# Convolution phase: full-width input and output products, with high and low parts of the magnitude stacked over the partitions

A Trainium2 kernel in raw Bass, reviewed for correctness before it was run.

## The reference

~~~python
import numpy as np
import jax
import jax.numpy as jnp
def _softmax(x, axis=-1):
    return jax.nn.softmax(x, axis=axis)
def _gelu(x):
    return jax.nn.gelu(x, approximate=True)
def _silu(x):
    return jax.nn.silu(x)
def _sigmoid(x):
    return jax.nn.sigmoid(x)
def _layernorm(x, axis=-1, eps=1e-05):
    m = jnp.mean(x, axis=axis, keepdims=True)
    v = jnp.var(x, axis=axis, keepdims=True)
    return (x - m) / jnp.sqrt(v + eps)
def _scatter_add(tgt, idx, src, axis=0):
    return tgt.at[idx].add(src)
def _segment_sum(src, seg, n):
    return jax.ops.segment_sum(src, seg, n)
kernel_name = 'mk_conv_attn_hybrid_d2_conv_nhwc768_r4_b21587'
def setup_inputs(seed: int=0):
    np.random.seed(seed)
    _w = jnp.asarray
    def _rec_inputs():
        import jax
        import jax.numpy as jnp
        _gk = jax.random.key(seed)
        x = -4.65e-05 + 0.9999 * jax.random.normal(jax.random.fold_in(_gk, 1), (16, 16, 16, 192), jnp.float32)
        return x
    x = _rec_inputs()
    def _L0_conv_setup():
        import jax, jax.numpy as jnp
        import numpy as np
        RATE = 0.25
        def _low_mask(w, h):
            line = int((w * h * RATE) ** 0.5 // 2)
            m = np.zeros((w, h), dtype=np.float32)
            m[w // 2 - line:w // 2 + line, h // 2 - line:h // 2 + line] = 1.0
            return jnp.asarray(m)
        def fft_low(x):
            xb = jnp.transpose(x, (0, 3, 2, 1))
            w, h = (xb.shape[-2], xb.shape[-1])
            mask = _low_mask(w, h)
            fft = jnp.fft.fftshift(jnp.fft.fft2(xb, norm='forward'), axes=(-2, -1))
            fft = fft * mask
            inv = jnp.fft.ifft2(jnp.fft.ifftshift(fft, axes=(-2, -1)), norm='forward').real
            inv = jnp.abs(inv)
            return jnp.transpose(inv, (0, 3, 2, 1))
        key = jax.random.key(seed)
        k_x, k_w1, k_b1, k_w2, k_b2 = jax.random.split(key, 5)
        B, H, W, C = (16, 16, 16, 192)
        Dh = int(C * 0.25)
        s1 = 1.0 / np.sqrt(C)
        s2 = 1.0 / np.sqrt(Dh)
        return {'x': jax.random.normal(k_x, (B, H, W, C), dtype=jnp.float32), 'W1': jax.random.uniform(k_w1, (Dh, C), jnp.float32, -s1, s1), 'b1': jax.random.uniform(k_b1, (Dh,), jnp.float32, -s1, s1), 'W2': jax.random.uniform(k_w2, (C, Dh), jnp.float32, -s2, s2), 'b2': jax.random.uniform(k_b2, (C,), jnp.float32, -s2, s2)}
    _L0_conv_all = _L0_conv_setup()
    _L0_conv_in = {k: v for k, v in _L0_conv_all.items() if k in ('W1', 'b1', 'W2', 'b2')}
    del _L0_conv_all
    def _L1_attn_setup():
        import jax, jax.numpy as jnp
        import numpy as np
        B, S, H_DIM = (8, 2048, 192)
        N_HEADS = 12
        HEAD_DIM = H_DIM // N_HEADS
        def rotate_half(x):
            x1, x2 = jnp.split(x, 2, axis=-1)
            return jnp.concatenate((-x2, x1), axis=-1)
        def rotary_emb(seq_len, dim, dtype):
            inv_freq = 1.0 / 10000.0 ** (jnp.arange(0, dim, 2, dtype=jnp.float32) / dim)
            seq = jnp.arange(seq_len, dtype=jnp.float32)
            freqs = jnp.einsum('i,j->ij', seq, inv_freq)
            emb = jnp.concatenate((freqs, freqs), axis=-1)
            return emb[None, :, None, :].astype(dtype)
        key = jax.random.key(seed)
        ks = jax.random.split(key, 7)
        sq = 1.0 / np.sqrt(H_DIM)
        return {'x': jax.random.normal(ks[0], (B, S, H_DIM), dtype=jnp.float32), 'Wq': jax.random.normal(ks[1], (H_DIM, H_DIM), dtype=jnp.float32) * sq, 'bq': jax.random.normal(ks[2], (H_DIM,), dtype=jnp.float32) * 0.02, 'Wk': jax.random.normal(ks[3], (H_DIM, HEAD_DIM), dtype=jnp.float32) * sq, 'bk': jax.random.normal(ks[4], (HEAD_DIM,), dtype=jnp.float32) * 0.02, 'Wv': jax.random.normal(ks[5], (H_DIM, HEAD_DIM), dtype=jnp.float32) * sq, 'bv': jax.random.normal(ks[6], (HEAD_DIM,), dtype=jnp.float32) * 0.02}
    _L1_attn_all = _L1_attn_setup()
    _L1_attn_in = {k: v for k, v in _L1_attn_all.items() if k in ('Wq', 'bq', 'Wk', 'bk', 'Wv', 'bv')}
    del _L1_attn_all
    def _L1_ffn_setup():
        import jax, jax.numpy as jnp
        import numpy as np
        K = 2
        key = jax.random.key(seed)
        ks = jax.random.split(key, 5)
        B, T, D, E, H = (2, 512, 192, 8, 384)
        x = jax.random.normal(ks[0], (B, T, D), dtype=jnp.float32)
        gate_w = jax.random.normal(ks[1], (E, D), dtype=jnp.float32) * (1.0 / np.sqrt(D))
        gate_bank = jax.random.normal(ks[2], (E, D, H), dtype=jnp.float32) * (1.0 / np.sqrt(D))
        up_bank = jax.random.normal(ks[3], (E, D, H), dtype=jnp.float32) * (1.0 / np.sqrt(D))
        down_bank = jax.random.normal(ks[4], (E, H, D), dtype=jnp.float32) * (1.0 / np.sqrt(H))
        return {'x': x, 'gate_w': gate_w, 'gate_bank': gate_bank, 'up_bank': up_bank, 'down_bank': down_bank}
    _L1_ffn_all = _L1_ffn_setup()
    _L1_ffn_in = {k: v for k, v in _L1_ffn_all.items() if k in ('gate_w', 'gate_bank', 'up_bank', 'down_bank')}
    del _L1_ffn_all
    return {'x': x, 'L0_conv_W1': _L0_conv_in['W1'], 'L0_conv_b1': _L0_conv_in['b1'], 'L0_conv_W2': _L0_conv_in['W2'], 'L0_conv_b2': _L0_conv_in['b2'], 'L1_attn_Wq': _L1_attn_in['Wq'], 'L1_attn_bq': _L1_attn_in['bq'], 'L1_attn_Wk': _L1_attn_in['Wk'], 'L1_attn_bk': _L1_attn_in['bk'], 'L1_attn_Wv': _L1_attn_in['Wv'], 'L1_attn_bv': _L1_attn_in['bv'], 'L1_ffn_gate_w': _L1_ffn_in['gate_w'], 'L1_ffn_gate_bank': _L1_ffn_in['gate_bank'], 'L1_ffn_up_bank': _L1_ffn_in['up_bank'], 'L1_ffn_down_bank': _L1_ffn_in['down_bank']}
def reference(x, L0_conv_W1, L0_conv_b1, L0_conv_W2, L0_conv_b2, L1_attn_Wq, L1_attn_bq, L1_attn_Wk, L1_attn_bk, L1_attn_Wv, L1_attn_bv, L1_ffn_gate_w, L1_ffn_gate_bank, L1_ffn_up_bank, L1_ffn_down_bank):
    import jax
    import jax.numpy as jnp
    def _L0_conv_ref(x, W1, b1, W2, b2):
        import jax, jax.numpy as jnp
        import numpy as np
        RATE = 0.25
        def _low_mask(w, h):
            line = int((w * h * RATE) ** 0.5 // 2)
            m = np.zeros((w, h), dtype=np.float32)
            m[w // 2 - line:w // 2 + line, h // 2 - line:h // 2 + line] = 1.0
            return jnp.asarray(m)
        def fft_low(x):
            xb = jnp.transpose(x, (0, 3, 2, 1))
            w, h = (xb.shape[-2], xb.shape[-1])
            mask = _low_mask(w, h)
            fft = jnp.fft.fftshift(jnp.fft.fft2(xb, norm='forward'), axes=(-2, -1))
            fft = fft * mask
            inv = jnp.fft.ifft2(jnp.fft.ifftshift(fft, axes=(-2, -1)), norm='forward').real
            inv = jnp.abs(inv)
            return jnp.transpose(inv, (0, 3, 2, 1))
        xs = jnp.einsum('bhwc,dc->bhwd', x, W1) + b1
        xs = jax.nn.gelu(xs, approximate=False)
        xs = fft_low(xs)
        xs = jnp.einsum('bhwd,cd->bhwc', xs, W2) + b2
        return x + xs
    def _L1_attn_ref(x, Wq, bq, Wk, bk, Wv, bv):
        import jax, jax.numpy as jnp
        import numpy as np
        B, S, H_DIM = (8, 2048, 192)
        N_HEADS = 12
        HEAD_DIM = H_DIM // N_HEADS
        def rotate_half(x):
            x1, x2 = jnp.split(x, 2, axis=-1)
            return jnp.concatenate((-x2, x1), axis=-1)
        def rotary_emb(seq_len, dim, dtype):
            inv_freq = 1.0 / 10000.0 ** (jnp.arange(0, dim, 2, dtype=jnp.float32) / dim)
            seq = jnp.arange(seq_len, dtype=jnp.float32)
            freqs = jnp.einsum('i,j->ij', seq, inv_freq)
            emb = jnp.concatenate((freqs, freqs), axis=-1)
            return emb[None, :, None, :].astype(dtype)
        b, s, _ = x.shape
        q = (x @ Wq + bq).reshape(b, s, N_HEADS, HEAD_DIM)
        k = (x @ Wk + bk).reshape(b, s, 1, HEAD_DIM)
        v = (x @ Wv + bv).reshape(b, s, 1, HEAD_DIM)
        k = jnp.broadcast_to(k, (b, s, N_HEADS, HEAD_DIM))
        v = jnp.broadcast_to(v, (b, s, N_HEADS, HEAD_DIM))
        pos = rotary_emb(s, HEAD_DIM, x.dtype)
        cos, sin = (jnp.cos(pos), jnp.sin(pos))
        q = q * cos + rotate_half(q) * sin
        k = k * cos + rotate_half(k) * sin
        scale = HEAD_DIM ** (-0.5)
        attn = jnp.einsum('bsid,bsjd->bsij', q, k) * scale
        attn = jax.nn.softmax(attn, axis=-1)
        out = jnp.einsum('bsij,bsjd->bsid', attn, v)
        return out.reshape(b, s, N_HEADS * HEAD_DIM)
    def _L1_ffn_ref(x, gate_w, gate_bank, up_bank, down_bank):
        import jax, jax.numpy as jnp
        import numpy as np
        K = 2
        logits = jnp.einsum('btd,ed->bte', x, gate_w)
        probs = jax.nn.softmax(logits, axis=-1)
        selected_probs, selected_idx = jax.lax.top_k(probs, K)
        selected_probs = selected_probs / (jnp.sum(selected_probs, axis=-1, keepdims=True) + 1e-08)
        a = jnp.einsum('btd,edh->bteh', x, gate_bank)
        u = jnp.einsum('btd,edh->bteh', x, up_bank)
        h = jax.nn.silu(a) * u
        y_all = jnp.einsum('bteh,ehd->bted', h, down_bank)
        y_sel = jnp.take_along_axis(y_all, selected_idx[..., None], axis=2)
        y = jnp.sum(y_sel * selected_probs[..., None], axis=2)
        return y
    def _gn(v, G=32, eps=1e-05):
        B_, H_, W_, C_ = v.shape
        g = v.reshape(B_, H_, W_, G, C_ // G)
        m = jnp.mean(g, axis=(1, 2, 4), keepdims=True)
        s = jnp.var(g, axis=(1, 2, 4), keepdims=True)
        return ((g - m) / jnp.sqrt(s + eps)).reshape(v.shape)
    def _ln_c(v, eps=1e-06):
        m = jnp.mean(v, axis=-1, keepdims=True)
        s = jnp.var(v, axis=-1, keepdims=True)
        return (v - m) / jnp.sqrt(s + eps)
    def _ln_t(v, eps=1e-05):
        m = jnp.mean(v, axis=-1, keepdims=True)
        s = jnp.var(v, axis=-1, keepdims=True)
        return (v - m) / jnp.sqrt(s + eps)
    def _to_tokens(v):
        B_, H_, W_, C_ = v.shape
        return v.reshape(B_, H_ * W_, C_)
    def _from_tokens(t, like):
        return t.reshape(like.shape)
    x = _L0_conv_ref(x, L0_conv_W1, L0_conv_b1, L0_conv_W2, L0_conv_b2)
    t = _to_tokens(x)
    t = t + _L1_attn_ref(_ln_t(t), L1_attn_Wq, L1_attn_bq, L1_attn_Wk, L1_attn_bk, L1_attn_Wv, L1_attn_bv)
    t = t + _L1_ffn_ref(_ln_t(t), L1_ffn_gate_w, L1_ffn_gate_bank, L1_ffn_up_bank, L1_ffn_down_bank)
    x = _from_tokens(t, x)
    return x
_drawn_inputs = setup_inputs
def setup_inputs(seed=0):
    import zlib
    import numpy as np
    out = dict(_drawn_inputs(seed))
    spreads = {}
    factors = {}
    for name, (base, spread) in spreads.items():
        noise = np.random.default_rng([zlib.crc32(name.encode()), seed]).standard_normal(out[name].shape)
        drawn = base * np.exp(spread * noise) if base else spread * noise
        out[name] = jnp.asarray(drawn.astype(out[name].dtype))
    for name, factor in factors.items():
        out[name] = (out[name] * factor).astype(out[name].dtype)
    return out
~~~

## The kernel before

This version passed the check below.

Parts that the change does not touch are left out, as marked.

~~~python
from contextlib import ExitStack
import concourse.bass as bass
from concourse import mybir
F32 = mybir.dt.float32
F32R = mybir.dt.float32r
I32 = mybir.dt.int32
ALU = mybir.AluOpType
ACT = mybir.ActivationFunctionType
AX = mybir.AxisListType
P = 128
IMAGES, SIDE, C = 16, 16, 192
SEQ = SIDE * SIDE
TOKENS = IMAGES * SEQ
DH = 48
DP = 64
CB = C - P
HEADS, HD = 12, 16
QW = C + 3 * HD
KC, VC = C, C + 2 * HD
EXPERTS, HID = 8, 384
TILES = TOKENS // P
QT = 4
QUADS = TILES // QT
HT, HR = 2, 4
LAG = 3
LAG_OUT = LAG + 1
RING = 2
XR = 12
AHEAD = XR - 2
YR = 4
PADS = 4
TILES_MAX = -(-(2 * TOKENS // P + EXPERTS - 1) // XR) * XR
GC = C + CB
ROW = GC + 8
EPS = 1e-5
SCALE = HD ** -0.5
# ... lines 37 to 49 left out
def program(nc, x, xT, w1, w2, lowpass, wqkv, cos, sin, gate, wgu, down, tri, ident, iotas, ytab, out):
    rows = nc.dram_tensor("rows", [TOKENS + P, ROW], F32)
    x_tiles = x.rearrange("(t p) c -> p t c", p=P)
    row_tiles = rows[0:TOKENS, :].rearrange("(t p) c -> p t c", p=P)
    with ExitStack() as whole:
        def keep(name, shape, dt=F32):
            return whole.enter_context(nc.sbuf_tensor(name, shape, dt))
# ... lines 57 to 67 left out
        lg = keep("lg", [P, TILES, EXPERTS])
        wqa, wqb = keep("wqa", [P, QW]), keep("wqb", [CB + 1, QW])
        ga, gb = keep("ga", [P, EXPERTS]), keep("gb", [CB, EXPERTS])
        cos_t, sin_t = keep("cos_t", [P, QT, 24]), keep("sin_t", [P, QT, 24])
        tables = [(dst[:, 2 * h:2 * h + 2, :], src.rearrange("(h p) d -> p h d", p=P))
                  for dst, src in ((cos_t, cos), (sin_t, sin)) for h in range(2)]
        later = [(wqa[:], wqkv[0:P, :]), (wqb[:], wqkv[P:C + 1, :]), (ga[:], gate[0:P, :]),
                 (gb[:], gate[P:C, :])] + tables
        conv_phase(nc, xs, shift, rstd, x_tiles, xT, w1, w2, lowpass, wgu, wa_hi, wa_lo, wb_hi, wb_lo, ytab, eye, ident,
                   later)
        attention_phase(nc, xs, shift, rstd, eye, wqa, wqb, cos_t, sin_t, ga, gb, rows, row_tiles, down, wd, lg, out)
        routing_phase(nc, lg, tri, iotas, row_tiles, idx_map, tile_exp, switch)
        expert_phase(nc, eye, rows, out, wa_hi, wa_lo, wb_hi, wb_lo, wd, idx_map, tile_exp, switch)
class Scope:
    def __init__(self, nc, stack, phase):
        self.nc, self.stack, self.phase = nc, stack, phase
    def sb(self, name, shape, dt=F32):
        return self.stack.enter_context(self.nc.sbuf_tensor(f"{self.phase}_{name}", shape, dt))
    def ps(self, name, shape):
        return self.stack.enter_context(self.nc.psum_tensor(f"{self.phase}_{name}", shape, F32))
    def sem(self, name):
        return self.stack.enter_context(self.nc.semaphore(f"{self.phase}_{name}"))
def conv_phase(nc, xs, shift, rstd, x_tiles, xT, w1, w2, lowpass, wgu, wa_hi, wa_lo, wb_hi, wb_lo, ytab, eye, ident,
               later):
    with ExitStack() as stack:
        a = Scope(nc, stack, "conv")
        w1a, w1b = a.sb("w1a", [P, DH]), a.sb("w1b", [CB + 1, DH])
        w2s = a.sb("w2s", [P, C])
        lp = a.sb("lp", [P, 2, SEQ])
        y_bias = a.sb("y_bias", [P, 1])
        xta, xtb = a.sb("xta", [P, RING, QT * P]), a.sb("xtb", [CB + 1, RING, QT * P])
        g = a.sb("g", [P, RING, 2, 2, DP])
        g_hi, g_lo = a.sb("g_hi", [P, RING, 2, 2, DP], F32R), a.sb("g_lo", [P, RING, 2, 2, DP], F32R)
        yt = a.sb("yt", [P, RING, SEQ])
        yt_hi, yt_lo = a.sb("yt_hi", [P, RING, SEQ], F32R), a.sb("yt_lo", [P, RING, SEQ], F32R)
        lp_hi, lp_lo = a.sb("lp_hi", [P, 2, SEQ], F32R), a.sb("lp_lo", [P, 2, SEQ], F32R)
        w2_hi, w2_lo = a.sb("w2_hi", [P, C], F32R), a.sb("w2_lo", [P, C], F32R)
        stage = a.sb("stage", [P, RING, 2, 2 * HID])
        stats, mv = a.sb("stats", [P, RING, QT, 6]), a.sb("mv", [P, RING, QT, 2])
        vtmp, half = a.sb("vtmp", [P, RING, QT]), a.sb("half", [P, 1])
        minus = a.sb("minus", [P, RING, QT])
        ps_w1, ps_f = a.ps("ps_w1", [P, RING, 512]), a.ps("ps_f", [P, RING, 512])
        ps_c = a.ps("ps_c", [P, RING, 2, 512])
        consts_in = a.sem("consts_in")
        xt_in = [a.sem(f"xt_in{s}") for s in range(RING)]
        x_in = [a.sem(f"x_in{s}") for s in range(RING)]
        stage_in = [a.sem(f"stage_in{s}") for s in range(RING)]
        filled = a.sem("filled")
        bias_row = a.sem("bias_row")
        w1_done, fft_done, w2_done = a.sem("w1_done"), a.sem("fft_done"), a.sem("w2_done")
        gelu_done, abs_done, hi_done = a.sem("gelu_done"), a.sem("abs_done"), a.sem("hi_done")
        added, stats_done, mv_done = a.sem("added"), a.sem("stats_done"), a.sem("mv_done")
        lo_done, eps_done, pow_done = a.sem("lo_done"), a.sem("eps_done"), a.sem("pow_done")
        mean_done, dev_done = a.sem("mean_done"), a.sem("dev_done")
        w1_in, later_in = a.sem("w1_in"), a.sem("later_in")
        const_hi_done, const_lo_done, lob_done = (a.sem(n) for n in ("const_hi_done", "const_lo_done", "lob_done"))
        g_lo_done, yt_lo_done = a.sem("g_lo_done"), a.sem("yt_lo_done")
        g_made = a.sem("g_made")
        pool_turn, dve_turn = a.sem("pool_turn"), a.sem("dve_turn")
        with nc.Block() as block:
            @block.sync
            def _(sp):
                sp.dma_start(w1a[:], w1[0:P, :]).then_inc(w1_in, 16)
                sp.dma_start(w1b[:], w1[P:C + 1, :]).then_inc(w1_in, 16)
                def load(i, s):
                    q = quad(i, s)
                    sp.wait_ge(w1_done, freed(q))
                    sp.dma_start(xta[:, s, :], xT[0:P, bass.ts(q, QT * P)]).then_inc(xt_in[s], 16)
                    sp.dma_start(xtb[0:CB, s, :], xT[P:C, bass.ts(q, QT * P)]).then_inc(xt_in[s], 16)
                def load_rows(i, s):
                    at = bass.ts(quad(i, s), QT)
                    sp.dma_start(xs[:, at, :], x_tiles[:, at, :]).then_inc(x_in[s], 16)
                def load_weights(i, s):
                    q = quad(i, s)
                    sp.wait_ge(lo_done, freed(q))
                    sp.wait_ge(lob_done, freed(q))
                    sp.dma_start(stage[:, s, 0], wgu[0:P, q, :]).then_inc(stage_in[s], 16)
                    for k in range(2):
                        sp.dma_start(stage[k * CB:(k + 1) * CB, s, 1], wgu[P:C, q, :]).then_inc(stage_in[s], 16)
                load(0, 0)
                load(0, 1)
                sp.dma_start(lp[:], lowpass.rearrange("(h p) s -> p h s", p=P)).then_inc(consts_in, 16)
                sp.dma_start(w2s[0:DH + 1, :], w2).then_inc(consts_in, 16)
                sp.dma_start(w2s[DP:DP + DH + 1, :], w2).then_inc(consts_in, 16)
                sp.dma_start(y_bias[:], ytab).then_inc(consts_in, 16)
                sp.dma_start(eye[:], ident).then_inc(consts_in, 16)
                load_rows(0, 0)
                load_rows(0, 1)
                load_weights(0, 0)
                with sp.Fori(1, QUADS // RING) as i:
                    for s in range(RING):
                        load(i, s)
                        load_rows(i, s)
                        load_weights(*turned(i, s - 1))
                load_weights(QUADS // RING - 1, 1)
                for dst, src in later:
                    sp.dma_start(dst, src).then_inc(later_in, 16)
                sp.wait_ge(later_in, 16 * len(later))
            @block.tensor
            def _(pe):
                pe.sem_inc(w1_done, RING)
                pe.sem_inc(fft_done, RING)
                pe.sem_inc(w2_done, RING)
                pe.wait_ge(w1_in, 2 * 16)
                pe.wait_ge(bias_row, 1)
                def in_product(i, s):
                    q = quad(i, s)
                    pe.wait_ge(xt_in[s], 32 * i + 32)
                    pe.wait_ge(gelu_done, freed(q))
                    for t in range(QT):
                        at = ps_w1[:, s, t * DH:(t + 1) * DH]
                        nc.tensor.matmul(at, xta[:, s, bass.ts(t, P)], w1a[:], start=True, stop=False)
                        last = nc.tensor.matmul(at, xtb[:, s, bass.ts(t, P)], w1b[:], start=False, stop=True)
                    last.then_inc(w1_done, 1)
                def lowpass_product(i, s):
                    q = quad(i, s)
                    pe.wait_ge(g_lo_done, made(q))
                    pe.wait_ge(abs_done, freed(q))
                    for h in range(2):
                        hi, lo = (v[:, s, h].rearrange("p m d -> p (m d)") for v in (g_hi, g_lo))
                        nc.tensor.matmul(ps_f[:, s, 0:SEQ], hi, lp_hi[:, h, :], start=(h == 0), stop=False)
                        nc.tensor.matmul(ps_f[:, s, 0:SEQ], hi, lp_lo[:, h, :], start=False, stop=False)
                        last = nc.tensor.matmul(ps_f[:, s, 0:SEQ], lo, lp_hi[:, h, :], start=False, stop=(h == 1))
                    last.then_inc(fft_done, 1)
                def out_product(i, s):
                    q = quad(i, s)
                    pe.wait_ge(yt_lo_done, made(q))
                    pe.wait_ge(added, freed(q))
                    for m in range(2):
                        k = slice(DP * m, DP * m + DH + 1)
                        for h in range(2):
                            at = ps_c[:, s, m, h * C:(h + 1) * C]
                            hi, lo = yt_hi[k, s, bass.ts(h, P)], yt_lo[k, s, bass.ts(h, P)]
                            nc.tensor.matmul(at, hi, w2_hi[k, :], start=True, stop=False)
                            nc.tensor.matmul(at, hi, w2_lo[k, :], start=False, stop=False)
                            last = nc.tensor.matmul(at, lo, w2_hi[k, :], start=False, stop=True)
                    last.then_inc(w2_done, 1)
                in_product(0, 0)
                in_product(0, 1)
                pe.wait_ge(const_lo_done, 1)
                lowpass_product(0, 0)
                with pe.Fori(1, QUADS // RING) as i:
                    in_product(i, 0)
                    lowpass_product(i - 1, 1)
                    out_product(i - 1, 0)
                    in_product(i, 1)
                    lowpass_product(i, 0)
                    out_product(i - 1, 1)
                last = QUADS // RING - 1
                lowpass_product(last, 1)
                out_product(last, 0)
                out_product(last, 1)
            @block.scalar
            def _(act):
                act.sem_inc(gelu_done, RING)
                act.sem_inc(abs_done, RING)
                act.sem_inc(hi_done, RING)
                act.wait_ge(consts_in, 5 * 16)
                act.wait_ge(filled, 2)
                nc.scalar.activation(lp_hi[:], lp[:], ACT.Copy)
                for k in (0, DP):
                    b = slice(k, k + DH + 1)
                    ins = nc.scalar.activation(w2_hi[b, :], w2s[b, :], ACT.Copy)
                ins.then_inc(const_hi_done, 1)
                def gelu(i, s):
                    q = quad(i, s)
                    act.wait_ge(w1_done, made(q))
                    act.wait_ge(fft_done, freed(q))
                    act.wait_ge(g_lo_done, freed(q))
                    nc.scalar.activation(g[:, s].rearrange("p h m d -> p m h d")[:, :, :, 0:DH],
                                         ps_w1[:, s, 0:QT * DH].rearrange("p (m h d) -> p m h d", m=2, h=2),
                                         ACT.Gelu).then_inc(g_made, 1)
                    act.wait_ge(g_made, q + 1)
                    nc.scalar.activation(g_hi[:, s], g[:, s], ACT.Copy).then_inc(gelu_done, 1)
                def magnitude(i, s):
                    q = quad(i, s)
                    act.wait_ge(fft_done, made(q))
                    act.wait_ge(w2_done, freed(q))
                    act.wait_ge(yt_lo_done, freed(q))
                    for dst in (yt, yt_hi):
                        ins = nc.scalar.activation(dst[:, s, :], ps_f[:, s, 0:SEQ], ACT.Abs, bias=y_bias[:, 0:1])
                    ins.then_inc(abs_done, 1)
                def split(i, s):
                    act.wait_ge(stage_in[s], 48 * i + 48)
                    nc.scalar.activation(wa_hi[:, quad(i, s), :], stage[:, s, 0], ACT.Copy)
                    nc.scalar.activation(wb_hi[:, quad(i, s), :], stage[:, s, 1], ACT.Copy).then_inc(hi_done, 1)
                gelu(0, 0)
                gelu(0, 1)
                magnitude(0, 0)
                split(0, 0)
                with act.Fori(1, QUADS // RING) as i:
                    gelu(i, 0)
                    magnitude(i - 1, 1)
                    split(i - 1, 1)
                    gelu(i, 1)
                    magnitude(i, 0)
                    split(i, 0)
                last = QUADS // RING - 1
                magnitude(last, 1)
                split(last, 1)
            @block.gpsimd
            def _(pool):
# ... lines 270 to 277 left out
                def split(i, s):
                    q = quad(i, s)
                    pool.wait_ge(hi_done, made(q))
                    pool.sem_inc(pool_turn, 1)
                    nc.gpsimd.tensor_tensor(wa_lo[:, q, :], stage[:, s, 0], wa_hi[:, q, :].bitcast(F32),
                                            ALU.subtract).then_inc(lo_done, 1)
                def deviation(i, s):
                    row_deviation(nc, pool, quad(i, s), s, mv, vtmp, minus, half, shift, rstd, mv_done, eps_done,
                                  pow_done, mean_done, dev_done, pool_turn)
                split(0, 0)
                with pool.Fori(1, QUADS // RING) as i:
                    split(i - 1, 1)
                    deviation(i - 1, 0)
                    split(i, 0)
                    deviation(i - 1, 1)
                last = QUADS // RING - 1
                split(last, 1)
                deviation(last, 0)
                deviation(last, 1)
            @block.vector
            def _(dve):
                nc.vector.memset(xtb[CB:CB + 1, :, :], 1.0).then_inc(bias_row, 1)
                dve.sem_inc(added, RING)
                dve.sem_inc(g_lo_done, RING)
                dve.sem_inc(yt_lo_done, RING)
                dve.sem_inc(lob_done, RING)
                dve.sem_inc(stats_done, RING)
                dve.sem_inc(mv_done, RING)
                def finish(i, s):
                    q = quad(i, s)
                    dve.wait_ge(x_in[s], 16 * i + 16)
                    dve.wait_ge(w2_done, made(q))
                    for m in range(2):
                        at = xs[:, bass.ts(2 * q + m, 2), :]
                        ins = nc.vector.tensor_tensor(
                            at, ps_c[:, s, m, 0:2 * C].rearrange("p (h c) -> p h c", h=2), at, ALU.add)
                    ins.then_inc(added, 1)
                    row_statistics(nc, dve, q, s, xs, stats, mv, added, stats_done, mv_done, pow_done, mean_done, dve_turn)
                dve.wait_ge(const_hi_done, 1)
                nc.vector.tensor_tensor(lp_lo[:], lp[:], lp_hi[:].bitcast(F32), ALU.subtract)
                for k in (0, DP):
                    b = slice(k, k + DH + 1)
                    ins = nc.vector.tensor_tensor(w2_lo[b, :], w2s[b, :], w2_hi[b, :].bitcast(F32), ALU.subtract)
                ins.then_inc(const_lo_done, 1)
                def g_low(i, s):
                    q = quad(i, s)
                    dve.wait_ge(gelu_done, made(q))
                    dve.wait_ge(fft_done, freed(q))
                    nc.vector.tensor_tensor(g_lo[:, s], g[:, s], g_hi[:, s].bitcast(F32),
                                            ALU.subtract).then_inc(g_lo_done, 1)
                def yt_low(i, s):
                    q = quad(i, s)
                    dve.wait_ge(abs_done, made(q))
                    dve.wait_ge(w2_done, freed(q))
                    nc.vector.tensor_tensor(yt_lo[:, s], yt[:, s], yt_hi[:, s].bitcast(F32),
                                            ALU.subtract).then_inc(yt_lo_done, 1)
                def split(i, s):
                    q = quad(i, s)
                    dve.wait_ge(hi_done, made(q))
                    nc.vector.tensor_tensor(wb_lo[:, q, :], stage[:, s, 1], wb_hi[:, q, :].bitcast(F32),
                                            ALU.subtract).then_inc(lob_done, 1)
                g_low(0, 0)
                g_low(0, 1)
                yt_low(0, 0)
                split(0, 0)
                with dve.Fori(1, QUADS // RING) as i:
                    g_low(i, 0)
                    yt_low(i - 1, 1)
                    finish(i - 1, 0)
                    split(i - 1, 1)
                    g_low(i, 1)
                    yt_low(i, 0)
                    finish(i - 1, 1)
                    split(i, 0)
                last = QUADS // RING - 1
                yt_low(last, 1)
                finish(last, 0)
# ... lines 355 to 369 left out
def row_deviation(nc, pool, q, s, mv, vtmp, minus, half, shift, rstd, mv_done, eps_done, pow_done, mean_done,
# ... lines 371 to 382 left out
    nc.gpsimd.tensor_tensor(shift[:, bass.ts(q, QT)], minus[:, s, :], rstd[:, bass.ts(q, QT)],
                            ALU.mult).then_inc(dev_done, 1)
def normalise(nc, q, xs, shift, rstd, dst):
    for t in range(QT):
        at = QT * q + t
        ins = nc.vector.tensor_scalar(dst[:, t, :], xs[:, at, :], rstd[:, bass.ds(at, 1)],
                                      shift[:, bass.ds(at, 1)], ALU.mult, ALU.add)
    return ins
def normalise_on_scalar(nc, q, xs, shift, rstd, dst):
    for t in range(QT):
        at = QT * q + t
        ins = nc.scalar.activation(dst[:, t, :], xs[:, at, :], ACT.Identity, bias=shift[:, bass.ds(at, 1)],
                                   scale=rstd[:, bass.ds(at, 1)])
    return ins
def transposes(nc, src, eye, bank_a, bank_b):
    for t in range(QT):
        nc.tensor.transpose(bank_a[:, bass.ts(t, P)], src[:, t, 0:P], eye[:])
        ins = nc.tensor.transpose(bank_b[0:CB, bass.ts(t, P)], src[:, t, P:C], eye[:])
    return ins
def attention_phase(nc, xs, shift, rstd, eye, wqa, wqb, cos_t, sin_t, ga, gb, rows, row_tiles, down, wd, lg, out):
    with ExitStack() as stack:
        a = Scope(nc, stack, "attn")
        xn, xr = a.sb("xn", [P, RING, QT, C]), a.sb("xr", [P, RING, QT, C])
        xa, xb = a.sb("xa", [P, RING, QT * P]), a.sb("xb", [CB + 1, RING, QT * P])
        ra, rb = a.sb("ra", [P, QT * P]), a.sb("rb", [CB, QT * P])
        qkv = a.sb("qkv", [P, RING, QT, QW])
        ka, kb, kr = a.sb("ka", [P, QT, 24]), a.sb("kb", [P, QT, 24]), a.sb("kr", [P, QT, 24])
# ... lines 410 to 418 left out
        zero = a.sb("zero", [P, ROW])
        ps_a, ps_b = a.ps("ps_a", [P, 512]), a.ps("ps_b", [CB, 512])
        ps_ra, ps_rb = a.ps("ps_ra", [P, 512]), a.ps("ps_rb", [CB, 512])
        ps_q = a.ps("ps_q", [P, RING, 2, 512])
        ps_lg = slice(2 * QW, 2 * QW + QT * EXPERTS)
        stored, filled, bias_row = a.sem("stored"), a.sem("filled"), a.sem("bias_row")
        stage_in = [a.sem(f"stage_in{s}") for s in range(RING)]
# ... lines 426 to 440 left out
        with nc.Block() as block:
# ... lines 442 to 475 left out
            def _(pe):
# ... lines 477 to 485 left out
                def turn_route(i, s):
# ... lines 487 to 489 left out
                    transposes(nc, xr[:, s], eye, ps_ra, ps_rb).then_inc(rtr_done, 1)
                def products(i, s, project=True, route=True):
                    q = quad(i, s)
                    pe.wait_ge(cp_done, freed(q))
                    if project:
                        pe.wait_ge(ev_done, made(q))
                        for t in range(QT):
                            at = ps_q[:, s, t // 2, (t % 2) * QW:(t % 2 + 1) * QW]
                            nc.tensor.matmul(at, xa[:, s, bass.ts(t, P)], wqa[:], start=True, stop=False)
                            ins = nc.tensor.matmul(at, xb[:, s, bass.ts(t, P)], wqb[:], start=False, stop=True)
                    if route:
                        pe.wait_ge(rev_done, made(q - LAG_OUT))
                        for t in range(QT):
                            at = ps_q[:, s, 0, ps_lg.start + t * EXPERTS:ps_lg.start + (t + 1) * EXPERTS]
                            nc.tensor.matmul(at, ra[:, bass.ts(t, P)], ga[:], start=True, stop=False)
                            ins = nc.tensor.matmul(at, rb[:, bass.ts(t, P)], gb[:], start=False, stop=True)
                    ins.then_inc(qkv_done, 1)
                turn(0, 0)
# ... lines 508 to 514 left out
            def _(act):
# ... lines 516 to 521 left out
                def out_of_psum(i, s):
                    q = quad(i, s)
                    act.wait_ge(tr_done, made(q))
                    act.wait_ge(qkv_done, freed(q))
                    nc.scalar.activation(xa[:, s, :], ps_a[:], ACT.Copy)
                    nc.scalar.activation(xb[0:CB, s, :], ps_b[:], ACT.Copy).then_inc(ev_done, 1)
                def route_out_of_psum(i, s):
                    q = quad(i, s)
                    act.wait_ge(rtr_done, made(q))
                    nc.scalar.activation(ra[:], ps_ra[:], ACT.Copy)
                    nc.scalar.activation(rb[:], ps_rb[:], ACT.Copy).then_inc(rev_done, 1)
                def copy_products(i, s, project=True, route=True):
                    q = quad(i, s)
                    act.wait_ge(qkv_done, made(q))
                    if project:
                        act.wait_ge(prod_done, freed(q))
                        act.wait_ge(res_done, freed(q))
                        for h in range(2):
                            ins = nc.scalar.activation(qkv[:, s, 2 * h:2 * h + 2, :],
                                                       ps_q[:, s, h, 0:2 * QW].rearrange("p (t c) -> p t c", t=2), ACT.Copy)
                    if route:
                        ins = nc.scalar.activation(lg[:, bass.ts(q - LAG_OUT, QT), :],
                                                   ps_q[:, s, 0, ps_lg].rearrange("p (t e) -> p t e", t=QT), ACT.Copy)
                    ins.then_inc(cp_done, 1)
                def exponential(i, s):
# ... lines 547 to 549 left out
                def split(i, s):
                    act.wait_ge(stage_in[s], 16 * i + 16)
                    nc.scalar.activation(wd[:, quad(i, s), :, 0, :], stage[:, s].rearrange("p (k c) -> p k c", k=3),
                                         ACT.Copy).then_inc(hi_done, 1)
                def norm_route(i, s):
                    q = quad(i, s)
# ... lines 556 to 573 left out
            def _(pool):
# ... lines 575 to 579 left out
                def rotate_key(i, s):
# ... lines 581 to 591 left out
                    pool.wait_ge(rope_step, 3 * q + 3)
                    nc.gpsimd.tensor_tensor(kk[:, s], kc[:], kd[:], ALU.subtract).then_inc(kk_done, 1)
                def split(i, s):
                    q = quad(i, s)
                    pool.wait_ge(hi_done, made(q))
                    pool.sem_inc(pool_turn, 1)
                    nc.gpsimd.tensor_tensor(wd[:, q, :, 1, :], stage[:, s].rearrange("p (k c) -> p k c", k=3),
                                            wd[:, q, :, 0, :].bitcast(F32), ALU.subtract).then_inc(lo_done, 1)
                def weigh_value(i, s):
                    q = quad(i, s)
# ... lines 602 to 604 left out
                    for h in range(2):
                        t = slice(2 * h, 2 * h + 2)
                        ins = nc.gpsimd.tensor_tensor(qkv[:, s, t, 0:C].rearrange("p t (h d) -> p t h d", h=HEADS),
                                                      bcast(w[:, t, :], 3, HD),
# ... lines 609 to 625 left out
            def _(dve):
                nc.vector.memset(xb[CB:CB + 1, :, :], 1.0).then_inc(bias_row, 1)
                for c in (xn_done, prod_done, score_done, diff_done, den_done, rec_done, wt_done, res_done,
                          stats_done, mv_done):
# ... lines 630 to 634 left out
                def scores(i, s):
                    q = quad(i, s)
                    dve.wait_ge(kk_done, made(q))
                    for h in range(2):
                        t = slice(2 * h, 2 * h + 2)
                        ins = nc.vector.tensor_tensor(
                            prod[:, t], qkv[:, s, t, 0:C].rearrange("p t (h d) -> p t h d", h=HEADS),
# ... lines 642 to 646 left out
                    dve.wait_ge(score_done, made(q))
                    nc.vector.tensor_tensor(diff[:, s], score[:, s], score[:, s], ALU.subtract).then_inc(diff_done, 1)
                def weights(i, s):
                    q = quad(i, s)
# ... lines 651 to 682 left out
def routing_phase(nc, lg, tri, iotas, row_tiles, idx_map, tile_exp, switch):
    E, T = EXPERTS, TILES
    with ExitStack() as stack:
# ... lines 686 to 694 left out
        pr, tmp, m1, m2, tmp2 = (a.sb(n, [P, T, E]) for n in ("pr", "tmp", "m1", "m2", "tmp2"))
        both, gates = a.sb("both", [P, T, E]), a.sb("gates", [P, T, E])
        base = lg
        tot, inc = a.sb("tot", [P, E, T]), a.sb("inc", [P, E, T])
# ... lines 699 to 718 left out
        with nc.Block() as block:
            @block.sync
            def _(sp):
                sp.dma_start(desc[:], iotas[1]).then_inc(desc_in, 16)
                for dst, src in consts:
                    sp.dma_start(dst[:], src).then_inc(consts_in, 16)
                sp.wait_ge(gates_done, 1)
                sp.dma_start(row_tiles[:, :, GC:ROW], gates[:]).then_inc(gates_out, 16)
# ... lines 727 to 731 left out
            def _(act):
# ... lines 733 to 735 left out
                def token_at(i, s):
                    q = HR * i + s
                    act.wait_ge(hot_done, q + 1)
                    for k in range(2):
                        for t in range(HT):
                            ins = nc.scalar.activation(hot_a[:, s, k, t, :], hot_j[:, s, k, t, :], ACT.Copy,
                                                       scale=idp[:, k, bass.ds(HT * q + t, 1)])
                    ins.then_inc(hot_a_done, 1)
# ... lines 744 to 747 left out
            def _(pe):
# ... lines 749 to 751 left out
                pe.wait_ge(filled, 1)
                flat = both[:].rearrange("p t e -> p (t e)")
                nc.tensor.matmul(ps_p[:, 0:T * E], trit[:], flat, start=True, stop=True)
                nc.tensor.matmul(ps_t[:, 0:T * E], ones[:], flat, start=True, stop=True).then_inc(counted, 1)
                for q in range(TILES // HT):
                    s = q % HR
# ... lines 758 to 764 left out
            def _(dve):
# ... lines 766 to 770 left out
                tt2, ts = nc.vector.tensor_tensor, nc.vector.tensor_scalar
                def reduce(dst, src, op):
                    then(nc.vector.tensor_reduce(dst, src, AX.X, op))
                def over(ap):
                    return bcast(ap, 2, E)
                mx, sm, rs, p1, f1, p2, f2, dn, rd, g1, g2 = (red[:, k, :] for k in range(11))
                reduce(mx, lg[:], ALU.max)
                tt2(lg[:], lg[:], over(mx), ALU.subtract).then_inc(diff_done, 1)
                dve.wait_ge(ex_done, 1)
                reduce(sm, pr[:], ALU.add)
# ... lines 781 to 794 left out
                then(tt2(m2[:], desc[:], over(f2), ALU.is_equal))
                tt2(both[:], m1[:], m2[:], ALU.add).then_inc(chosen, 1)
                then(tt2(dn, p1, p2, ALU.add))
                then(ts(dn, dn, 1e-8, None, ALU.add))
# ... lines 799 to 810 left out
                then(ts(ce[:], inc[:, :, T - 1], float(P - 1), None, ALU.add))
                tt2(tot[:], inc[:], tot[:], ALU.subtract)
                then(nc.vector.tensor_copy(cei[:], ce[:]))
                then(ts(cei[:], cei[:], 7, None, ALU.arith_shift_right))
                then(nc.vector.tensor_copy(ce[:], cei[:]))
                then(nc.vector.tensor_tensor_scan(cum[:], ones[:, 0:E], ce[:], 0.0, ALU.mult, ALU.add))
                then(tt2(start[:], cum[:], ce[:], ALU.subtract))
                stt = nc.vector.scalar_tensor_tensor
                then(stt(out=tot[:], in0=bcast(start[:], 2, T), scalar=float(P), in1=tot[:], op0=ALU.mult, op1=ALU.add))
# ... lines 820 to 851 left out
def expert_phase(nc, eye, rows, out, wa_hi, wa_lo, wb_hi, wb_lo, wd, idx_map, tile_exp, switch):
    with ExitStack() as stack:
# ... lines 854 to 869 left out
        N = TILES_MAX
        with nc.Block() as block:
# ... lines 872 to 891 left out
            def _(pe):
# ... lines 893 to 896 left out
                def turn_x(i, r):
# ... lines 898 to 900 left out
                    nc.tensor.transpose(ps_x[:, P:2 * P], xt[:, slot, P:GC], eye[:]).then_inc(xt_done, 1)
                def product(r, e, dst, col, done):
                    s = r % RING
                    at = dst[:, s, 0:HID]
                    w = bass.ds(col, HID)
                    hb = x_hi[:, s, P:2 * P]
                    nc.tensor.matmul(at, x_hi[:, s, 0:P], wa_hi[:, e, w], start=True, stop=False)
                    nc.tensor.matmul(at, x_hi[:, s, 0:P], wa_lo[:, e, w], start=False, stop=False)
                    nc.tensor.matmul(at, x_lo[:, s, :], wa_hi[:, e, w], start=False, stop=False)
                    nc.tensor.matmul(at, hb, wb_hi[:, e, w], start=False, stop=False)
                    nc.tensor.matmul(at, hb, wb_lo[:, e, w], start=False, stop=True).then_inc(done, 1)
                def turn_h(i, r):
                    j, s = XR * i + r, r % RING
# ... lines 914 to 918 left out
                def down_product(r, e):
                    s = r % RING
                    both, first = ps_y[:, s, 0:2 * C], ps_y[:, s, 0:C]
                    for k in range(3):
                        hi, lo = h_hi[:, s, bass.ts(k, P)], h_lo[:, s, bass.ts(k, P)]
                        halves = wd[:, bass.ds(e, 1), k].rearrange("p e h c -> p (e h c)")
                        high = wd[:, bass.ds(e, 1), k, 0].rearrange("p e c -> p (e c)")
                        if k == 2:
                            nc.tensor.matmul(first, lo, high, start=False, stop=False)
                        ins = nc.tensor.matmul(both, hi, halves, start=(k == 0), stop=(k == 2))
                        if k < 2:
# ... lines 930 to 967 left out
            def _(act):
                for c in (x_hi_done, silu_done, h_hi_done, weighed):
                    act.sem_inc(c, RING)
                def x_high(i, r):
                    j, s = XR * i + r, r % RING
                    act.wait_ge(xt_done, made(j))
                    nc.scalar.activation(x_hi[:, s, :], ps_x[:, 0:2 * P], ACT.Copy).then_inc(x_hi_done, 1)
                def silu(i, r):
                    j, s = XR * i + r, r % RING
                    act.wait_ge(gate_done, made(j))
                    nc.scalar.activation(sg[:, s, :], ps_g[:, s, 0:HID], ACT.Silu).then_inc(silu_done, 1)
                def h_high(i, r):
                    j, s = XR * i + r, r % RING
                    act.wait_ge(ht_done, made(j))
                    nc.scalar.activation(h_hi[:, s, :], ps_h[:, 0:HID], ACT.Copy).then_inc(h_hi_done, 1)
                def weigh(i, r):
                    j, slot, s = XR * i + r, r % XR, r % RING
# ... lines 985 to 1015 left out
            def _(dve):
                for c in (x_lo_done, x_lob_done, hid_done, h_lo_done, y_done):
                    dve.sem_inc(c, RING)
                def x_low(i, r):
                    j, s = XR * i + r, r % RING
                    dve.wait_ge(x_hi_done, made(j))
                    nc.vector.tensor_tensor(x_lo[:, s, :], ps_x[:, 0:P], x_hi[:, s, 0:P].bitcast(F32),
                                            ALU.subtract).then_inc(x_lo_done, 1)
                    b = x_hi[CB:P, s, P:2 * P]
                    nc.vector.tensor_tensor(b, ps_x[CB:P, P:2 * P], b.bitcast(F32), ALU.subtract).then_inc(x_lob_done, 1)
                def hidden(i, r):
                    j, s = XR * i + r, r % RING
# ... lines 1028 to 1030 left out
                def h_low(i, r):
                    j, s = XR * i + r, r % RING
                    dve.wait_ge(h_hi_done, made(j))
                    nc.vector.tensor_tensor(h_lo[:, s, :], ps_h[:, 0:HID], h_hi[:, s, :].bitcast(F32),
                                            ALU.subtract).then_inc(h_lo_done, 1)
                def add_parts(i, r, wait=True):
                    j, s = XR * i + r, r % RING
                    if wait:
# ... lines 1039 to 1085 left out
def kernel(**inputs):
# ... lines 1087 to 1105 left out
    iotas = [
        rep(np.arange(P)),
        rep(np.tile(EXPERTS - np.arange(EXPERTS), TILES)),
        rep(np.tile((np.arange(TILES) > 0), EXPERTS)),
# ... lines 1110 to 1137 left out
    ap = {k: nc.dram_tensor(f"in_{k}", v.shape, mb.dt.from_np(v.dtype), kind="ExternalInput").ap()
          for k, v in arrays.items()}
    out = nc.dram_tensor("out_0", (TOKENS + PADS * P, C), mb.dt.float32, kind="ExternalOutput").ap()
# ... lines 1141 to 1145 left out
~~~

## The change

The output product of the conv phase should use all 128 rows of the array. For image `m`, the high part of the magnitude stays in its own 64-partition block and the low part goes into the other block. One matmul against `w2_hi` and one against `w2_lo` then replace three 49-row matmuls. The input product is widened to 128 columns per token tile with zero-padded `w1a` and `w1b`, and `w2s` is zero-filled so that its spare rows add nothing.

~~~diff
--- before.py
+++ after.py
@@ -90,17 +90,17 @@
 def conv_phase(nc, xs, shift, rstd, x_tiles, xT, w1, w2, lowpass, wgu, wa_hi, wa_lo, wb_hi, wb_lo, ytab, eye, ident,
                later):
     with ExitStack() as stack:
         a = Scope(nc, stack, "conv")
-        w1a, w1b = a.sb("w1a", [P, DH]), a.sb("w1b", [CB + 1, DH])
+        w1a, w1b = a.sb("w1a", [P, P]), a.sb("w1b", [CB + 1, P])
         w2s = a.sb("w2s", [P, C])
         lp = a.sb("lp", [P, 2, SEQ])
         y_bias = a.sb("y_bias", [P, 1])
         xta, xtb = a.sb("xta", [P, RING, QT * P]), a.sb("xtb", [CB + 1, RING, QT * P])
         g = a.sb("g", [P, RING, 2, 2, DP])
         g_hi, g_lo = a.sb("g_hi", [P, RING, 2, 2, DP], F32R), a.sb("g_lo", [P, RING, 2, 2, DP], F32R)
         yt = a.sb("yt", [P, RING, SEQ])
-        yt_hi, yt_lo = a.sb("yt_hi", [P, RING, SEQ], F32R), a.sb("yt_lo", [P, RING, SEQ], F32R)
+        yt_hl = a.sb("yt_hl", [P, RING, 2, SEQ], F32R)
         lp_hi, lp_lo = a.sb("lp_hi", [P, 2, SEQ], F32R), a.sb("lp_lo", [P, 2, SEQ], F32R)
         w2_hi, w2_lo = a.sb("w2_hi", [P, C], F32R), a.sb("w2_lo", [P, C], F32R)
         stage = a.sb("stage", [P, RING, 2, 2 * HID])
         stats, mv = a.sb("stats", [P, RING, QT, 6]), a.sb("mv", [P, RING, QT, 2])
@@ -121,15 +121,16 @@
         mean_done, dev_done = a.sem("mean_done"), a.sem("dev_done")
         w1_in, later_in = a.sem("w1_in"), a.sem("later_in")
         const_hi_done, const_lo_done, lob_done = (a.sem(n) for n in ("const_hi_done", "const_lo_done", "lob_done"))
         g_lo_done, yt_lo_done = a.sem("g_lo_done"), a.sem("yt_lo_done")
-        g_made = a.sem("g_made")
+        g_made, w2_filled, wide = a.sem("g_made"), a.sem("w2_filled"), a.sem("wide")
         pool_turn, dve_turn = a.sem("pool_turn"), a.sem("dve_turn")
         with nc.Block() as block:
             @block.sync
             def _(sp):
-                sp.dma_start(w1a[:], w1[0:P, :]).then_inc(w1_in, 16)
-                sp.dma_start(w1b[:], w1[P:C + 1, :]).then_inc(w1_in, 16)
+                sp.wait_ge(wide, 2)
+                sp.dma_start(w1a[:, 0:DH], w1[0:P, :]).then_inc(w1_in, 16)
+                sp.dma_start(w1b[:, 0:DH], w1[P:C + 1, :]).then_inc(w1_in, 16)
                 def load(i, s):
                     q = quad(i, s)
                     sp.wait_ge(w1_done, freed(q))
                     sp.dma_start(xta[:, s, :], xT[0:P, bass.ts(q, QT * P)]).then_inc(xt_in[s], 16)
@@ -146,8 +147,9 @@
                         sp.dma_start(stage[k * CB:(k + 1) * CB, s, 1], wgu[P:C, q, :]).then_inc(stage_in[s], 16)
                 load(0, 0)
                 load(0, 1)
                 sp.dma_start(lp[:], lowpass.rearrange("(h p) s -> p h s", p=P)).then_inc(consts_in, 16)
+                sp.wait_ge(w2_filled, 1)
                 sp.dma_start(w2s[0:DH + 1, :], w2).then_inc(consts_in, 16)
                 sp.dma_start(w2s[DP:DP + DH + 1, :], w2).then_inc(consts_in, 16)
                 sp.dma_start(y_bias[:], ytab).then_inc(consts_in, 16)
                 sp.dma_start(eye[:], ident).then_inc(consts_in, 16)
@@ -174,9 +176,9 @@
                     q = quad(i, s)
                     pe.wait_ge(xt_in[s], 32 * i + 32)
                     pe.wait_ge(gelu_done, freed(q))
                     for t in range(QT):
-                        at = ps_w1[:, s, t * DH:(t + 1) * DH]
+                        at = ps_w1[:, s, t * P:(t + 1) * P]
                         nc.tensor.matmul(at, xta[:, s, bass.ts(t, P)], w1a[:], start=True, stop=False)
                         last = nc.tensor.matmul(at, xtb[:, s, bass.ts(t, P)], w1b[:], start=False, stop=True)
                     last.then_inc(w1_done, 1)
                 def lowpass_product(i, s):
@@ -193,15 +195,13 @@
                     q = quad(i, s)
                     pe.wait_ge(yt_lo_done, made(q))
                     pe.wait_ge(added, freed(q))
                     for m in range(2):
-                        k = slice(DP * m, DP * m + DH + 1)
                         for h in range(2):
                             at = ps_c[:, s, m, h * C:(h + 1) * C]
-                            hi, lo = yt_hi[k, s, bass.ts(h, P)], yt_lo[k, s, bass.ts(h, P)]
-                            nc.tensor.matmul(at, hi, w2_hi[k, :], start=True, stop=False)
-                            nc.tensor.matmul(at, hi, w2_lo[k, :], start=False, stop=False)
-                            last = nc.tensor.matmul(at, lo, w2_hi[k, :], start=False, stop=True)
+                            both = yt_hl[:, s, m, bass.ts(h, P)]
+                            nc.tensor.matmul(at, both, w2_hi[:], start=True, stop=False)
+                            last = nc.tensor.matmul(at, both, w2_lo[:], start=False, stop=True)
                     last.then_inc(w2_done, 1)
                 in_product(0, 0)
                 in_product(0, 1)
                 pe.wait_ge(const_lo_done, 1)
@@ -224,29 +224,28 @@
                 act.sem_inc(hi_done, RING)
                 act.wait_ge(consts_in, 5 * 16)
                 act.wait_ge(filled, 2)
                 nc.scalar.activation(lp_hi[:], lp[:], ACT.Copy)
-                for k in (0, DP):
-                    b = slice(k, k + DH + 1)
-                    ins = nc.scalar.activation(w2_hi[b, :], w2s[b, :], ACT.Copy)
-                ins.then_inc(const_hi_done, 1)
+                nc.scalar.activation(w2_hi[:], w2s[:], ACT.Copy).then_inc(const_hi_done, 1)
                 def gelu(i, s):
                     q = quad(i, s)
                     act.wait_ge(w1_done, made(q))
                     act.wait_ge(fft_done, freed(q))
                     act.wait_ge(g_lo_done, freed(q))
                     nc.scalar.activation(g[:, s].rearrange("p h m d -> p m h d")[:, :, :, 0:DH],
-                                         ps_w1[:, s, 0:QT * DH].rearrange("p (m h d) -> p m h d", m=2, h=2),
+                                         ps_w1[:, s].rearrange("p (m h d) -> p m h d", m=2, h=2)[:, :, :, 0:DH],
                                          ACT.Gelu).then_inc(g_made, 1)
                     act.wait_ge(g_made, q + 1)
                     nc.scalar.activation(g_hi[:, s], g[:, s], ACT.Copy).then_inc(gelu_done, 1)
                 def magnitude(i, s):
                     q = quad(i, s)
                     act.wait_ge(fft_done, made(q))
                     act.wait_ge(w2_done, freed(q))
                     act.wait_ge(yt_lo_done, freed(q))
-                    for dst in (yt, yt_hi):
-                        ins = nc.scalar.activation(dst[:, s, :], ps_f[:, s, 0:SEQ], ACT.Abs, bias=y_bias[:, 0:1])
+                    nc.scalar.activation(yt[:, s, :], ps_f[:, s, 0:SEQ], ACT.Abs, bias=y_bias[:, 0:1])
+                    for m in range(2):
+                        b = slice(DP * m, DP * (m + 1))
+                        ins = nc.scalar.activation(yt_hl[b, s, m, :], ps_f[b, s, 0:SEQ], ACT.Abs, bias=y_bias[b, 0:1])
                     ins.then_inc(abs_done, 1)
                 def split(i, s):
                     act.wait_ge(stage_in[s], 48 * i + 48)
                     nc.scalar.activation(wa_hi[:, quad(i, s), :], stage[:, s, 0], ACT.Copy)
@@ -295,9 +294,12 @@
                 deviation(last, 0)
                 deviation(last, 1)
             @block.vector
             def _(dve):
+                nc.vector.memset(w1a[:], 0.0).then_inc(wide, 1)
+                nc.vector.memset(w1b[:], 0.0).then_inc(wide, 1)
                 nc.vector.memset(xtb[CB:CB + 1, :, :], 1.0).then_inc(bias_row, 1)
+                nc.vector.memset(w2s[:], 0.0).then_inc(w2_filled, 1)
                 dve.sem_inc(added, RING)
                 dve.sem_inc(g_lo_done, RING)
                 dve.sem_inc(yt_lo_done, RING)
                 dve.sem_inc(lob_done, RING)
@@ -314,12 +316,10 @@
                     ins.then_inc(added, 1)
                     row_statistics(nc, dve, q, s, xs, stats, mv, added, stats_done, mv_done, pow_done, mean_done, dve_turn)
                 dve.wait_ge(const_hi_done, 1)
                 nc.vector.tensor_tensor(lp_lo[:], lp[:], lp_hi[:].bitcast(F32), ALU.subtract)
-                for k in (0, DP):
-                    b = slice(k, k + DH + 1)
-                    ins = nc.vector.tensor_tensor(w2_lo[b, :], w2s[b, :], w2_hi[b, :].bitcast(F32), ALU.subtract)
-                ins.then_inc(const_lo_done, 1)
+                nc.vector.tensor_tensor(w2_lo[:], w2s[:], w2_hi[:].bitcast(F32),
+                                        ALU.subtract).then_inc(const_lo_done, 1)
                 def g_low(i, s):
                     q = quad(i, s)
                     dve.wait_ge(gelu_done, made(q))
                     dve.wait_ge(fft_done, freed(q))
@@ -328,10 +328,13 @@
                 def yt_low(i, s):
                     q = quad(i, s)
                     dve.wait_ge(abs_done, made(q))
                     dve.wait_ge(w2_done, freed(q))
-                    nc.vector.tensor_tensor(yt_lo[:, s], yt[:, s], yt_hi[:, s].bitcast(F32),
-                                            ALU.subtract).then_inc(yt_lo_done, 1)
+                    for m in range(2):
+                        b, o = slice(DP * m, DP * (m + 1)), slice(DP * (1 - m), DP * (2 - m))
+                        ins = nc.vector.tensor_tensor(yt_hl[o, s, m, :], yt[b, s], yt_hl[b, s, m, :].bitcast(F32),
+                                                      ALU.subtract)
+                    ins.then_inc(yt_lo_done, 1)
                 def split(i, s):
                     q = quad(i, s)
                     dve.wait_ge(hi_done, made(q))
                     nc.vector.tensor_tensor(wb_lo[:, q, :], stage[:, s, 1], wb_hi[:, q, :].bitcast(F32),
~~~

## The check

The check is the build for the chip, then a run in the instruction-level simulator with its race detector on. The run must end, and the outputs must be finite and agree with the reference within bounds. The ways it can end:

A. it passes
B. a data race: two accesses to the same memory (SBUF, PSUM or DRAM) that nothing orders, a PSUM bank conflict among them
C. a semaphore race: a wait that different increments can meet, or an increment or clear that is not ordered with a wait and can change what the wait sees
D. deadlock or hang: instructions wait on each other for ever, whether the build finds the cycle, the simulator stops, or the run times out
E. NaN or inf turns up in an output or on the way
F. wrong values: finite, but they differ from the reference by more than the check allows
G. a read of memory that was never written or still holds another tile's data, or an access out of bounds
H. the build refuses the kernel: no space, an operand or instruction that the hardware rules do not allow, or a check of the builder such as low-precision accumulation
I. the chip stops the program with an error

## The review, before the run

**Stacked operand `yt_hl`.** This is the riskiest part. In `magnitude`, ACT writes `yt_hl[b, s, m, :]` with `b` = 0:64 for m=0 and 64:128 for m=1. In `yt_low`, DVE writes `yt_hl[o, s, m, :]` with `o` = 64:128, then 0:64. Together they cover all 128 partitions of both `m` slices.
- RAW: DVE waits `abs_done, made(q)`, which sits on the last of three in-order ACT writes. PE waits `yt_lo_done, made(q)`, which sits on the second DVE write. ACT's high parts reach PE through DVE, as `yt_hi` did before.
- WAR: ACT waits `w2_done` and `yt_lo_done` at `freed(q)`, and DVE waits `w2_done, freed(q)`. Both cover PE's read two quads earlier.
- The two DVE instructions share no bytes: one reads the 0:64 rows of slice 0, the other the 64:128 rows of slice 1, and their outputs are the opposite blocks.
- Each of `abs_done`, `yt_lo_done` and `w2_done` still rises once per quad, so the RING pre-increments still fit.

**Partition shift.** The subtract reads both SBUF inputs at start partition 64m and writes at 64(1-m). The Trainium skill's VectorE page restricts only the SBUF inputs to a common start. It tracks the output's start quadrant separately, so a different output start looks legal. Starts 0 and 64 with 64 partitions are aligned. This line deserves the least trust.

**Algebra.** `w2s` holds w2 in rows 0:49 and again in 64:113. `both.T @ w2_hi` gives hi·w2_hi + lo·w2_hi, and `both.T @ w2_lo` gives hi·w2_lo + lo·w2_lo. The last term is new and only improves accuracy. Row 48 of each block is the bias row: if the bias table gives 1 there, hi is 1 and lo is 0, so b2 is counted once.

**Spare rows.** Rows 49:64 and 113:128 now enter the contraction. `w2s[:]` is zeroed, so `w2_hi` and `w2_lo` are zero there. `yt` was already computed on all 128 rows from the padded `g`, which ACT already copied whole into `g_hi`. The fill of `g` is not shown but is unchanged. Finite times zero is zero.

**Zero fills.**
- `wide`: two DVE memsets add 1 each, and SP waits for 2 before the DMAs into `w1a[:, 0:DH]` and `w1b[:, 0:DH]`. PE waits `w1_in` 32 and also `bias_row`, which DVE raises after both memsets.
- `w2_filled`: SP waits 1 before both w2 DMAs. ACT waits `consts_in` 80 = 5·16, so the memset is ordered through SP and the DMA. DVE reads `w2s` after `const_hi_done`.
- DVE has no wait before these memsets, and the two loads that SP issues before `w2_filled` need only DVE's `wide` and PE's pre-increment. There is no cycle.

**Input product.** Four slices of 128 fp32 columns fill 512 columns, exactly one bank of `ps_w1[:, s]`. Each accumulation group closes before the next opens. `gelu` views the bank as (m h d) with d=128 and takes 0:48; t = 2m + h matches the old order. PE refills after `gelu_done, freed(q)`.

**PSUM.** 2 + 2 + 4 banks, unchanged. ACT's three reads of `ps_f` all precede `abs_done`, which PE waits on.

**SBUF.** `yt_hl` takes 4096 bytes per partition, the same as `yt_hi` plus `yt_lo`. `w1a` and `w1b` add 640 bytes in all. A count for the conv phase gives roughly 208,000 bytes against about 212,800 usable, so there is room, though hidden declarations make this an estimate.

**Dtypes.** Both matmul operands of the output product are F32R and are written as F32R by ACT or DVE. The subtract reads through `bitcast(F32)`, as before.

**Chances.** A 0.88, B 0.03, C 0.01, D 0.01, E 0.01, F 0.02, G 0.01, H 0.03, I 0.00.

Forecast: A

## The result

The version passed the check. It also gave the right result on a Trainium2 chip.

## Why

The version passed the check and gave the right result on a trn2 chip. No run with a part left out is shown, so the slips below are reasoned from the code and were not run.

**Stacked operand.** For image m, ACT fills the block `b = slice(DP * m, DP * (m + 1))` of `yt_hl[b, s, m, :]`. DVE then fills the opposite block, `o = slice(DP * (1 - m), DP * (2 - m))`. Rows 0:64 and 64:128 of both slices are therefore written before PE reads `both = yt_hl[:, s, m, bass.ts(h, P)]`.

- ACT to DVE: `dve.wait_ge(abs_done, made(q))`, with the increment on the last of three ACT writes.
- DVE to PE: `pe.wait_ge(yt_lo_done, made(q))`, with the increment on the second DVE write. ACT's parts reach PE through the same chain.
- Reuse of a slot: ACT and DVE both wait `w2_done, freed(q)`, and ACT also waits `yt_lo_done, freed(q)`.

If `o` had been written as `b`, the low part would have overwritten the high part. The other block would have held no data for that image. If the increment had been moved to the m=0 instruction, PE could have read slice 1 before its low part landed.

**Partition shift.** The subtract reads `yt[b, s]` and `yt_hl[b, s, m, :]` from the same start partition and writes at another. The Trainium skill's VectorE page has the compiler back end compare the start partitions of the SBUF inputs, not of the output. The passing build and chip run agree with that. Two inputs with different starts would have been refused by that rule.

**Spare rows.** The contraction grew from 49 rows to 128. Rows 49:64 and 113:128 of `w2s` receive no DMA, so `nc.vector.memset(w2s[:], 0.0)` is what makes the full `w2_hi` copy and the full `w2_lo` subtract legal. Without it, ACT would read memory never written, which the simulator fills with NaN.

The memset must also land before the two w2 DMAs. `sp.wait_ge(w2_filled, 1)` orders that. Dropping the wait would leave the memset unordered with the DMAs, and zeros could replace weights.

**Algebra.** `w2s` carries w2 at row 0 and again at row `DP`, so the high and low parts meet the same weights. `both` against `w2_hi` gives hi·w2_hi + lo·w2_hi. `both` against `w2_lo` gives hi·w2_lo plus the small lo·w2_lo, which the older form left out. The bias is counted once if the bias row of `yt` is exactly 1, since its low part is then 0. The old kernel needed the same.

**Input product.** `wide` rises twice, once per memset, and `sp.wait_ge(wide, 2)` needs both. A wait for 1 would let the `w1b` DMA race its memset. Four slices of 128 fp32 columns fill the 512-column bank exactly. The GELU view `"p (m h d) -> p m h d"` now spans the whole bank and takes columns 0:48 of each slice. Keeping the old `0:QT * DH` range would have mixed padding with data.

**No cycle.** DVE's memsets stand first in its block with no wait before them. SP's two loads before `w2_filled` need only DVE's `wide` and PE's pre-increment of `w1_done`, which PE makes before its own waits.

**Not settled.** The bodies of `freed` and `made`, the fill of `g` and the contents of `ytab` are not printed. Their correctness is inferred from the pass and from the earlier version that used them. The evidence says nothing about speed.

## On a chip

A simulator pass alone would leave open whether the silicon really takes a VectorE output that starts in a different 32-partition quadrant from its inputs, and whether real timing upholds the cross-engine order. Here the version also gave the right result on a Trainium2 chip, so both held in that result. The quadrant point rests on this run and on the VectorE skill page, whose back-end check covers the starts of the inputs and not of the output; the order rests on the waits in the code.

## The review in hindsight

The review forecast A and was right. The deciding step was tracing `yt_hl` by partition block: "Together they cover all 128 partitions of both `m` slices", followed by the RAW and WAR chains through `abs_done`, `yt_lo_done` and `w2_done`. That closed the main new hazard, a single buffer written by two engines and read whole by a third.

It also found the second condition, that `w2s` needs zeros in rows the DMAs never write, and showed that the memset comes before the DMAs through `w2_filled`.

It named the partition-shifted subtract as the place of least trust. It judged that place likely legal by separating the rule on inputs from the start of the output, which the build and the chip run bear out.

The SBUF total was given as an estimate that depends on hidden declarations. The build now confirms that the kernel fits, though not the figure itself. No real flaw shows.

## What to carry to other kernels

When a matmul is widened to rows or columns it did not use before, list every newly read byte of both operands and find who writes it, what orders that write before the matmul, and, where the write shares bytes with a DMA that fills part of the same tensor, what orders it before that DMA. When one operand is assembled by two engines, check that their blocks tile the whole range and that the reader's semaphore covers both writers. For a VectorE instruction that moves data between partition blocks, compare the start partitions of its two SBUF inputs with each other; on trn2 the output here started elsewhere and gave the right result.
